# A change to a kernel

A Trainium2 kernel in raw Bass. Each change is traced through the code before it is run; then its result is given, and at the end why.

## The inputs

From the reference program:

~~~python
kernel_name = 'mk_decoder_postln_d1_seqx_r2_418d53'
~~~

The reference program's inputs, by name, type and shape:

~~~text
x: float32 [4, 1024, 512]
ctx_1024: float32 [4, 64, 512]
L0_attn_norm1_w: float32 [512]
L0_attn_norm2_w: float32 [512]
L0_attn_in_proj_w: float32 [2048, 512]
L0_attn_conv_w: float32 [1024, 1, 4]
L0_attn_conv_b: float32 [1024]
L0_attn_x_proj_w: float32 [64, 1024]
L0_attn_dt_proj_w: float32 [1024, 32]
L0_attn_dt_proj_b: float32 [1024]
L0_attn_A_log: float32 [1024, 16]
L0_attn_D: float32 [1024]
L0_attn_out_proj_w: float32 [512, 1024]
L0_attn_w1: float32 [2048, 512]
L0_attn_w2: float32 [2048, 512]
L0_attn_w3: float32 [512, 2048]
L0_xattn_Wq: float32 [512, 512]
L0_xattn_bq: float32 [512]
L0_xattn_Wk: float32 [512, 512]
L0_xattn_bk: float32 [512]
L0_xattn_Wv: float32 [512, 512]
L0_xattn_bv: float32 [512]
L0_xattn_Wo: float32 [512, 512]
L0_xattn_bo: float32 [512]
L0_xattn_w1: float32 [64, 3]
L0_xattn_b1: float32 [64]
L0_xattn_w2: float32 [64, 64]
L0_xattn_b2: float32 [64]
L0_xattn_w3: float32 [1, 64]
L0_xattn_b3: float32 [1]
L0_ffn_W: float32 [512, 512]
L0_ffn_b: float32 [512]
L0_ffn_R: float32 [8, 512]
L0_ffn_A: float32 [8, 16, 512]
L0_ffn_B: float32 [8, 512, 16]
~~~

## The kernel

This version passes the check below. Parts that the changes do not touch are left out, as marked.

~~~python
import numpy as np
import concourse.bass as bass
from concourse import mybir
from contextlib import ExitStack
P = 128
BATCH, SEQ, DM, DI, NS, DTR, DFF = 4, 1024, 512, 1024, 16, 32, 2048
HEADS, KEYS, HID = 16, 64, 64
DK = DM // HEADS
EXPERTS, RANK = 8, 16
CH = 512
CHUNKS = BATCH * SEQ // CH
TT = CH // P
KC = DM // P
JB = DI // P
FB = DFF // P
PAIRS = JB // 2
STEPS = PAIRS * NS
EPS = 1e-5
LOG_T = float(np.log(10.0))
RA = EXPERTS + P
CONSTS = 14
def front(c):
    got = [("turn_in", c)] + [("conv", c, i) for i in range(JB + 2)]
    got += [("proj", c), ("dt", c, 0), ("dt", c, 1), ("sp1", c, 0), ("sp1", c, 1), ("sp2", c, 0), ("sp3", c, 0),
            ("sp2", c, 1), ("sp3", c, 1), ("sp4", c, 0), ("sp4", c, 1), ("du", c, 0)]
    return got
def end_and_front(c):
    got = [("out", c, 0), ("ht", c, 0), ("ht", c, 1), ("ht", c, 2), ("ht", c, 3)]
    nxt = front(c + 1) if c + 1 < CHUNKS else []
    got += nxt[:2] + [("rms", c)] + nxt[2:3] + [("turn_out", c)] + nxt[3:]
    return got
def scan(c):
    got = []
    for p in range(PAIRS):
# ... lines 35 to 46 left out
        elif c + 1 < CHUNKS:
            side[9] = [("norm", c + 1)]
        for n in range(NS):
            got.append(("step", c, p * NS + n))
            got += side.get(n, [])
    return got + [("step", c, STEPS)]
def norm(c, w):
    return [("var", c, w), ("rstd", c, w), ("scale", c, w)]
def swiglu(c):
    got = []
    for g in range(2):
        f = 8 * g
        got += [("h", c, f), ("h", c, f + 1)]
        for i in range(8):
            got += [("hg", c, f + i)] + ([("h", c, f + i + 2)] if i < 6 else [])
        got += [("w3", c, 2 * g), ("w3a", c, 2 * g), ("w3", c, 2 * g + 1), ("w3a", c, 2 * g + 1)]
    return got
def stats(c):
    got = [("sc1", c, 0)]
    for t in range(TT):
        got += [("mx", c, t)]
        for q in range(4):
            got += [("e1", c, t, q)]
            if q == 2 and t + 1 < TT:
                got += [("sc1", c, t + 1)]
    return got + [("ent", c)]
def attention(c):
    got = [("sc2", c, 0), ("e2", c, 0, 0), ("e2", c, 0, 1)]
    for t in range(TT):
        more = t + 1 < TT
        got += [("flip", c, t)] + ([("sc2", c, t + 1)] if more else [])
        got += [("val", c, t)] + ([("e2", c, t + 1, 0)] if more else [])
        got += [("on", c, t)] + [("fl2", c, t)] + ([("e2", c, t + 1, 1)] if more else [])
        got += [("wo", c, t), ("woa", c, t)]
    return got
def mixture(c):
    got = norm(c, 1) + [("turn", c, 1), ("ra", c), ("logits", c), ("base", c, 0), ("top2", c), ("base", c, 1), ("gh", c),
                        ("lora", c), ("fin", c, 0), ("mixed", c, 0), ("base", c, 2), ("fin", c, 1), ("mixed", c, 1),
                        ("base", c, 3), ("fin", c, 2), ("mixed", c, 2), ("fin", c, 3), ("mixed", c, 3)]
    return got + norm(c, 2)
def dense_first(c):
    return swiglu(c) + norm(c, 0) + [("turn", c, 0), ("query", c)] + stats(c)
def dense_of(c):
    b, half = divmod(c, 2)
    got = []
    if half == 1:
        if b:
            got += attention(c - 2) + mixture(c - 2)
        got += dense_first(c - 1)
    elif b:
        got += dense_first(c - 1) + [("mean", c - 1), ("mlp", c - 1), ("clip", c - 1), ("temper", c - 1)]
        got += attention(c - 2) + mixture(c - 2)
    return got
COST = {"h": 7, "hg": 0.5, "w3": 14, "w3a": 1, "var": 3, "rstd": 0.5, "scale": 3, "turn": 4, "query": 14, "sc1": 1, "mx": 2,
        "e1": 3.3, "ent": 1, "mean": 4, "mlp": 5, "clip": 1.5, "temper": 1.5, "sc2": 1, "e2": 3.5, "flip": 2.5, "val": 2,
        "on": 1, "fl2": 2, "wo": 5, "woa": 1, "ra": 4, "logits": 2, "top2": 5, "gh": 1, "lora": 2, "base": 4.5, "fin": 1,
        "mixed": 1}
FRONT_SHARE = 0.12
def merged(mixer, dense):
    def weight(u):
        return 5 if u[0] == "step" else 0 if u[0] in ("z", "zt", "zg") else 3 * FRONT_SHARE
    m_all, d_all = sum(weight(u) for u in mixer) * 0.98, sum(COST[u[0]] for u in dense)
    got, left, m_sum, d_sum = [], list(dense), 0, 0
    for u in mixer:
        got.append(u)
        m_sum += weight(u)
        while left and (d_sum + COST[left[0][0]]) * m_all <= m_sum * d_all:
            d_sum += COST[left[0][0]]
            got.append(left.pop(0))
    return got + left
def whole_plan():
    got = [("norm", 0)] + front(0)
# ... lines 119 to 130 left out
def kv_after(c):
    return ("woa", c, TT - 1)
PLAN = whole_plan()
NO = {}
# ... lines 135 to 140 left out
RING_F, RING_D, LAZY = (0, 1, 2, 3), (4, 5, 6), 7
def bank_uses():
    use, count, at = {}, [0] * 8, {"F": 0, "D": 0}
    def give(key, bank):
        use[key] = (bank, count[bank])
        count[bank] += 1
    def ring(which, key):
        banks = RING_F if which == "F" else RING_D
        give(key, banks[at[which] % len(banks)])
        at[which] += 1
    def decays(c, k):
        for jj in range(2):
            give(("da", c, k, jj), jj)
    for u in PLAN:
        kind, c = u[0], u[1]
# ... lines 156 to 170 left out
        elif kind == "step" and i < STEPS:
            if i == 0:
                decays(c, 0)
            if i + 1 < STEPS:
                decays(c, i + 1)
            if i % NS == 0:
                for jj in range(2):
                    give(("yp", c, i // NS, jj), 2 + jj)
        elif kind == "out":
            for t in range(TT):
                give(("out", c, t), t)
            at["F"] = 0
        elif kind == "turn_out":
            for c4 in range(KC):
                ring("F", ("ft", c, c4))
        elif kind == "h":
            ring("D", ("h1", c, i))
            ring("D", ("h2", c, i))
        elif kind == "w3":
            for tt in range(2):
                ring("D", ("w3", c, i, tt))
        elif kind == "turn":
            for c4 in range(KC):
                ring("D", ("tr", c, i, c4))
        elif kind == "query":
            for c4 in range(KC):
                ring("D", ("q", c, c4))
        elif kind in ("sc1", "sc2"):
            for hf in range(2):
                ring("D", (kind, c, i, hf))
# ... lines 201 to 219 left out
USE = bank_uses()
# ... lines 221 to 223 left out
        kind, c = u[0], u[1]
# ... lines 225 to 241 left out
DW_FIRST, DW_SRC, DW_RELEASE = dense_weights()
DSLOTS, MSLOTS = 4, 4
W_X, W_Z, W_O, W_END = 4, 5, 9, 13
class Chain:
    def __init__(self, eng, sem):
        self.eng, self.sem, self.n = eng, sem, 0
    def link(self, ins):
        self.n += 1
        ins.then_inc(self.sem, 1)
        self.eng.wait_ge(self.sem, self.n)
def decoder_layer(nc, A, out):
    f32 = mybir.dt.float32
    ALU = mybir.AluOpType
    ACT = mybir.ActivationFunctionType
    AX = mybir.AxisListType.X
    ctx = ExitStack()
    with ctx:
        def sb(name, shape):
            return ctx.enter_context(nc.sbuf_tensor(name, shape, f32))
        def sem(name):
            return ctx.enter_context(nc.semaphore(name))
        ident = sb("ident", [P, P])
# ... lines 264 to 269 left out
        def col(n):
            nonlocal o
            o += n
            return cols[:, o - n:o]
        norm1, norm2, bq_c = col(KC), col(KC), col(KC)
        conv_b, d_skip = col(JB), col(JB)
# ... lines 276 to 299 left out
        hb = sb("hb", [P, 4, 2, CH])
# ... lines 301 to 312 left out
        fT = sb("fT", [P, KC, CH])
# ... lines 314 to 347 left out
        ps = ctx.enter_context(nc.psum_tensor("ps", [P, 8, 512], f32))
        bc_dram = nc.dram_tensor("bc_dram", (2, 2 * NS, CH), f32, kind="Internal").ap()
        k_dram = nc.dram_tensor("k_dram", (BATCH, KC, P, KEYS), f32, kind="Internal").ap()
        v_dram = nc.dram_tensor("v_dram", (BATCH, KEYS, DM), f32, kind="Internal").ap()
# ... lines 352 to 356 left out
        S = {n: sem(n) for n in names}
# ... lines 358 to 364 left out
        s = type("Sems", (), S)
        def take(eng, key):
            bank, n = USE[key]
            if n:
                eng.wait_ge(free[bank], n)
            return ps[:, bank]
        def filled(eng, key):
            bank, n = USE[key]
            eng.wait_ge(full[bank], n + 1)
            return ps[:, bank]
        def emptied(eng, key):
            bank, n = USE[key]
            eng.wait_ge(free[bank], n + 1)
        def full_of(key):
            return full[USE[key][0]]
        def free_of(key):
            return free[USE[key][0]]
        def mix_in(eng, c, m):
            n = W_END * c + m
            eng.wait_ge(wm_in[n % MSLOTS], 16 * (n // MSLOTS + 1))
            return wmix[:, n % MSLOTS]
        def dense_in(eng, n):
            eng.wait_ge(wd_in[n % DSLOTS], 16 * (n // DSLOTS + 1))
            return wdf[:, n % DSLOTS]
        def at_least(eng, sem_, value):
            if value > 0:
                eng.wait_ge(sem_, value)
        block = ctx.enter_context(nc.Block())
        @block.sync
        def _(sp):
            for dst, src in ((ident[:, :], A["identity"]), (e64[:, :], A["e64"]), (w_ra[:, :, :], A["w_ra"]),
                             (w_b[:, :], A["w_b"]), (w_dt[:, :], A["w_dt"]), (cols[:, :], A["cols"]),
                             (a_neg[:, :, :], A["a_log"]), (t_w1[:, :], A["t_w1"]), (t_w2[:, 0:HID], A["t_w2"]),
                             (t_w3c[:, :], A["t_w3"]), (t_b[0:HID, 0:1], A["t_b1"]), (t_b[0:HID, 1:2], A["t_b2"]),
                             (t_b[:, 2:3], A["t_b3"].partition_broadcast(P)), (f_sc[:, :], A["f_sc"])):
                sp.dma_start(dst, src).then_inc(s.const_in, 16)
            sp.dma_start(hbf[:, 0:1024], A["ctxT"]).then_inc(s.ctx_in, 16)
            sp.dma_start(u[:, 0:4, :], A["wk"]).then_inc(s.ctx_in, 16)
            sp.dma_start(u[:, 4:8, :], A["wv"]).then_inc(s.ctx_in, 16)
            sp.dma_start(gg[:, 0, :], A["bv"].partition_broadcast(P)).then_inc(s.ctx_in, 16)
# ... lines 405 to 422 left out
            def load_x(c):
                if c == CHUNKS:
                    return
                if c:
                    for c4 in range(KC):
                        filled(sp, ("xt", c - 1, c4))
                    sp.wait_ge(s.ss_ready, c)
                sp.dma_start(xm[:, :, :], A["x"][c // 2, c % 2]).then_inc(s.x_in, 16)
            def load_dense(n):
                if n >= DSLOTS:
                    how, what = DW_RELEASE[n - DSLOTS]
                    if how == "mark":
                        sp.wait_ge(s.mark, what)
                    else:
                        filled(sp, what)
                name, i = DW_SRC[n]
                sp.dma_start(wdf[:, n % DSLOTS], A[name][i]).then_inc(wd_in[n % DSLOTS], 16)
            def load_b(c, k):
                if k >= STEPS:
                    return
                n = c * STEPS + k
                at_least(sp, s.s1_ready, n - 2)
                sp.dma_start(bc[:, 0, k % 3], bc_dram[c % 2, k % NS].partition_broadcast(P)).then_inc(b_in[k % 3], 16)
            def load_c(c, k):
                if k >= STEPS:
                    return
                n = c * STEPS + k
                at_least(sp, s.s3_done, n - 2)
                sp.dma_start(bc[:, 1, k % 3], bc_dram[c % 2, NS + k % NS].partition_broadcast(P)
                             ).then_inc(c_in[k % 3], 16)
# ... lines 453 to 484 left out
            for unit in PLAN:
# ... lines 486 to 520 left out
                elif kind == "scale" and i == 2:
                    sp.wait_ge(s.ln_done, NO[unit] + 1)
                    sp.dma_start(out[b, half], res[:, half, :, :]).then_inc(out_stored[half], 16)
                elif kind == "woa" and i == TT - 1 and half and b + 1 < BATCH:
# ... lines 525 to 528 left out
        def _(pool):
            nc.gpsimd.memset(kbd[:, :, :], 0.0).then_inc(s.zeroed, 1)
            nc.gpsimd.memset(vbd[:, :, :], 0.0).then_inc(s.zeroed, 1)
            nc.gpsimd.memset(sta[:, :, :], 0.0).then_inc(s.zeroed, 1)
            nc.gpsimd.memset(eps_t[:, :], EPS).then_inc(s.zeroed, 1)
            nc.gpsimd.memset(ones_t[:, :], 1.0).then_inc(s.zeroed, 1)
            nc.gpsimd.memset(negs_t[:, :], -1.0).then_inc(s.zeroed, 1)
            nc.gpsimd.memset(zero3[:, :], 0.0).then_inc(s.zeroed, 1)
            nc.gpsimd.memset(t_w2[:, HID:P], 0.0).then_inc(s.zeroed, 1)
            TTn = nc.gpsimd.tensor_tensor
            def times_b(c, k):
                n = c * STEPS + k
                if k % NS == 0:
                    pool.wait_ge(s.dtu_ready, c * PAIRS + k // NS + 1)
                pool.wait_ge(b_in[k % 3], 16 * loads(c, k))
                at_least(pool, s.sum_done, n - 3)
                TTn(hb[:, k % 4], dtu[:, :, :], bc[:, 0, k % 3].unsqueeze(1).broadcast_to([P, 2, CH]), ALU.mult
                    ).then_inc(s.s1_ready, 1)
            def times_c(c, k):
                n = c * STEPS + k
                emptied(pool, ("da", c, k, 0))
                emptied(pool, ("da", c, k, 1))
                if c % 2 == 0:
                    pool.wait_ge(s.st_saved, (c // 2) * STEPS + k + 1)
                pool.wait_ge(c_in[k % 3], 16 * loads(c, k))
                TTn(hb[:, k % 4], hb[:, k % 4], bc[:, 1, k % 3].unsqueeze(1).broadcast_to([P, 2, CH]), ALU.mult
                    ).then_inc(s.s3_done, 1)
            def loads(c, k):
                return c * len(range(k % 3, STEPS, 3)) + k // 3 + 1
            for unit in PLAN:
                kind, c = unit[0], unit[1]
                i = unit[2] if len(unit) > 2 else None
                b, half = divmod(c, 2)
                if kind == "du":
                    emptied(pool, ("dt", c, 2 * i))
                    emptied(pool, ("dt", c, 2 * i + 1))
                    at_least(pool, s.s1_ready, c * STEPS + i * NS)
                    TTn(dtu[:, :, :], dt[:, i % 2], u[:, 2 * i:2 * i + 2], ALU.mult).then_inc(s.dtu_ready, 1)
                elif kind == "step" and i < STEPS:
                    for k in (0, 1, 2) if i == 0 else (i + 2,) if i + 2 < STEPS else ():
                        times_b(c, k)
                    times_c(c, i)
                elif kind == "ht":
                    emptied(pool, ("out", c, i))
                    TTn(res[:, half, i], ht[:, i], res[:, half, i], ALU.add).then_inc(s.res_in, 1)
        @block.scalar
        def _(act):
            A_ = nc.scalar.activation
# ... lines 577 to 579 left out
            ch.link(A_(a_neg[:, :, :], a_neg[:, :, :], ACT.Exp))
            A_(a_neg[:, :, :], a_neg[:, :, :], ACT.Copy, scale=-1.0).then_inc(s.act_consts, 1)
            A_(ln1[:, :], zero3[:, 0:1], ACT.Ln, bias=ones_t[:, 0:1]).then_inc(s.act_consts, 1)
            for c4 in range(KC):
# ... lines 584 to 588 left out
            def decays(c, k):
                p, n = divmod(k, NS)
                for jj in range(2):
                    j = 2 * p + jj
                    if n == 0:
                        emptied(act, ("dt", c, j))
                    key = ("da", c, k, jj)
                    dst = take(act, key)
                    A_(dst, dt[:, p % 2, jj], ACT.Exp, scale=a_neg[:, j, n:n + 1]).then_inc(full_of(key), 1)
            for unit in PLAN:
                kind, c = unit[0], unit[1]
# ... lines 600 to 602 left out
                if kind == "norm":
# ... lines 604 to 609 left out
                    act.wait_ge(s.ss_ready, c + 1)
                    A_(smi[:, 1, :], smi[:, 0, :], ACT.Sqrt, bias=eps_t[:, 0:1], scale=1.0 / DM).then_inc(s.sd_ready, 1)
                elif kind == "turn_in":
                    act.wait_ge(s.rstd_ready, c + 1)
                    for t in range(TT):
                        ins = A_(dgi[:, t], ident[:, :], ACT.Copy, scale=smi[:, 2, t:t + 1])
                    ins.then_inc(s.dg_ready, 1)
                    for c4 in range(KC):
                        key = ("xt", c, c4)
                        A_(xnT[:, c4], filled(act, key), ACT.Copy, scale=norm1[:, c4:c4 + 1]).then_inc(free_of(key), 1)
                elif kind == "conv":
                    if i == 0:
                        at_least(act, s.sum_done, c * STEPS)
                    if i >= 2:
                        j = i - 2
                        act.wait_ge(s.conv_done, c * JB + j + 1)
                        at_least(act, s.u_ready, c * JB + j - 1)
                        A_(th[:, j % 2], acc[:, j % 3], ACT.Tanh).then_inc(s.th_ready, 1)
                    if i < JB:
                        j = i
                        key = ("u", c, j)
                        src = filled(act, key)
                        at_least(act, s.conv_done, c * JB + j - 1)
                        A_(up[:, j % 2, 0:3], halo[:, j] if half else zero3[:, :], ACT.Copy)
                        A_(up[:, j % 2, 3:515], src, ACT.Copy)
                        if half == 0:
                            A_(halo[:, j], src[:, CH - 3:CH], ACT.Copy)
                        at_least(act, s.u_ready, c * JB + j - 2)
                        A_(acc[:, j % 3], src, ACT.Identity, bias=conv_b[:, j:j + 1], scale=conv_w[:, j, 3:4]
                           ).then_inc(free_of(key), 1)
# ... lines 640 to 653 left out
                elif kind == "sp3":
                    bank = USE[("dt", c, i)][0]
                    act.wait_ge(s.w_ready, no + 1)
                    act.wait_ge(s.t_ready, no + 1)
                    A_(ps[:, bank], spw[:, i % 2], ACT.Ln, bias=ones_t[:, 0:1]).then_inc(s.l_ready, 1)
                elif kind == "step" and i < STEPS:
                    if i == 0:
                        decays(c, 0)
                    if i + 1 < STEPS:
                        decays(c, i + 1)
                    p, n = divmod(i, NS)
                    if half == 0:
                        emptied(act, ("da", c, i, 0))
                        emptied(act, ("da", c, i, 1))
                        A_(state[:, 2 * p:2 * p + 2, n], hb[:, i % 4, :, CH - 1], ACT.Copy).then_inc(s.st_saved, 1)
                    if n == 0:
                        for jj in range(2):
                            key = ("yp", c, p, jj)
                            dst = take(act, key)
                            A_(dst, u[:, 2 * p + jj], ACT.Copy, scale=d_skip[:, 2 * p + jj:2 * p + jj + 1]
                               ).then_inc(full_of(key), 1)
                elif kind == "zt":
                    src = filled(act, ("z", c, i))
                    if i:
                        emptied(act, ("z", c, i - 1))
                    elif c:
                        emptied(act, ("z", c - 1, JB - 1))
                    A_(zt[:, :], src, ACT.Tanh, scale=0.5).then_inc(s.zt_ready, 1)
                elif kind == "ht":
                    emptied(act, ("out", c, i))
                    if i == 0 and c:
                        for c4 in range(KC):
                            filled(act, ("q", c - 1, c4))
                    A_(fT[:, i], ht[:, i], ACT.Square, accum_out=smo[:, 0, i:i + 1]).then_inc(s.ss2_ready, 1)
                elif kind == "rms":
                    act.wait_ge(s.ss2_ready, TT * (c + 1))
                    A_(smo[:, 1, :], smo[:, 0, :], ACT.Sqrt, bias=eps_t[:, 0:1], scale=1.0 / DM).then_inc(s.sd2_ready, 1)
                    act.wait_ge(s.rstd2_ready, c + 1)
                    for t in range(TT):
                        ins = A_(dgo[:, t], ident[:, :], ACT.Copy, scale=smo[:, 2, t:t + 1])
                    ins.then_inc(s.dg2_ready, 1)
                elif kind == "turn_out":
                    for c4 in range(KC):
                        key = ("ft", c, c4)
                        A_(fT[:, c4], filled(act, key), ACT.Copy, scale=norm2[:, c4:c4 + 1]).then_inc(free_of(key), 1)
                elif kind == "hg":
                    src = filled(act, ("h1", c, i))
                    if no >= 2:
                        emptied(act, ("h2", c, i - 2) if i >= 2 else ("h2", c - 1, FB - 2 + i))
                    A_(t1[:, i % 2], src, ACT.Tanh, scale=0.5).then_inc(s.t1_ready, 1)
                elif kind == "var":
                    act.wait_ge(s.ln_var, no + 1)
# ... lines 706 to 712 left out
                elif kind == "turn":
                    dst = fT if i == 0 else qT[:, :, half * CH:(half + 1) * CH]
                    for c4 in range(KC):
                        key = ("tr", c, i, c4)
                        A_(dst[:, c4], filled(act, key), ACT.Copy).then_inc(free_of(key), 1)
                elif kind == "query":
                    for c4 in range(KC):
# ... lines 720 to 722 left out
                elif kind == "e1":
                    t, q = i, unit[3]
                    hf, pw = q // 2, q % 2
                    if q == 0:
                        act.wait_ge(s.mx_ready, NO[("mx", c, t)] + 1)
                    if t == 0 and q == 0:
                        at_least(act, s.ent_done, c)
                    key = ("sc1", c, t, hf)
                    bank = ps[:, USE[key][0]].rearrange("p (h k) -> p h k", k=KEYS)
                    if pw:
                        act.wait_ge(s.e1_done, 2 * NO[("mx", c, t)] + hf + 1)
                    for h in range(8):
                        acc_h = se[:, pw, t, 8 * hf + h:8 * hf + h + 1]
# ... lines 736 to 750 left out
                elif kind == "clip":
                    act.wait_ge(s.tm_dve, b + 1)
                    A_(tmp16[:, 3], tmp16[:, 3], ACT.Exp, scale=-1.0).then_inc(s.tm_act, 1)
                elif kind == "e2":
                    t, hf = i, unit[3]
# ... lines 756 to 771 left out
                elif kind == "fl2":
                    if i:
                        filled(act, ("wo", c, i - 1))
                    key = ("f2", c, i)
                    A_(oT, filled(act, key), ACT.Copy).then_inc(free_of(key), 1)
                elif kind == "logits":
                    act.wait_ge(s.gl_ready, no + 1)
                    A_(gate[:, 0], gate[:, 0], ACT.Exp).then_inc(s.ge_ready, 1)
                elif kind == "lora":
                    key = ("gt", c)
                    A_(ghT, filled(act, key), ACT.Copy).then_inc(free_of(key), 1)
        @block.vector
        def _(dve):
            V = nc.vector
            ch = Chain(dve, s.dve_self)
            def bcast(ap, n):
                return ap.unsqueeze(len(ap.shape)).broadcast_to([*ap.shape, n])
            dve.wait_ge(s.const_in, 16 * CONSTS)
            V.tensor_scalar(conv_b, conv_b, 0.5, None, ALU.mult)
            V.tensor_copy(t_w3[:, :], t_w3c[:, :].broadcast_to([HID, P])).then_inc(s.dve_consts, 1)
            V.tensor_scalar(conv_w, conv_w, 0.5, None, ALU.mult).then_inc(s.dve_consts, 1)
            dve.wait_ge(s.ctx_in, 64)
            for b in range(BATCH):
                dve.wait_ge(s.kv_full, KC + b + 1)
                V.tensor_tensor(hbf[0:KEYS, 2048 + b * 512:2048 + b * 512 + 512], ps[0:KEYS, 4 + b], gg[0:KEYS, 0, :],
                                ALU.add).then_inc(s.v_out, 1)
            dve.wait_ge(s.act_consts, 2)
            dve.wait_ge(s.dve_consts, 2)
            dve.wait_ge(s.zeroed, 8)
            dve.wait_ge(s.kv_stored, 16 * 2 * BATCH)
            def total(c, k):
                n = c * STEPS + k
                p = k // NS
                dve.wait_ge(s.s3_done, n + 1)
                if k % NS == 0:
                    filled(dve, ("yp", c, p, 0))
                    filled(dve, ("yp", c, p, 1))
                else:
                    dve.wait_ge(s.sum_done, n)
                V.tensor_tensor(ps[:, 2:4], ps[:, 2:4], hb[:, k % 4], ALU.add).then_inc(s.sum_done, 1)
            for unit in PLAN:
                kind, c = unit[0], unit[1]
                i = unit[2] if len(unit) > 2 else None
                b, half = divmod(c, 2)
                no = NO[unit]
                if kind == "norm":
                    dve.wait_ge(s.sd_ready, c + 1)
                    V.reciprocal(smi[:, 2, :], smi[:, 1, :]).then_inc(s.rstd_ready, 1)
                elif kind == "conv":
                    if 1 <= i <= JB:
                        j = i - 1
                        emptied(dve, ("u", c, j))
                        for tap in (2, 1, 0):
                            ins = V.scalar_tensor_tensor(acc[:, j % 3], up[:, j % 2, tap:tap + CH],
                                                         conv_w[:, j, tap:tap + 1], acc[:, j % 3], ALU.mult, ALU.add)
                            if tap:
                                ch.link(ins)
# ... lines 829 to 839 left out
                elif kind == "sp4":
# ... lines 841 to 844 left out
                    ch.link(V.scalar_tensor_tensor(bank, bank, ln1[:, 0:1], spw[:, i % 2], ALU.subtract, ALU.subtract))
                    V.tensor_tensor(dt[:, (i // 2) % 2, i % 2], bank, spe[:, i % 2], ALU.add).then_inc(free_of(key), 1)
                elif kind == "step":
                    if i < STEPS:
                        n = c * STEPS + i
                        p, nn = divmod(i, NS)
                        dve.wait_ge(s.s1_ready, n + 1)
                        if half and i == 0:
                            dve.wait_ge(s.st_saved, (b + 1) * STEPS)
                        for jj in range(2):
                            key = ("da", c, i, jj)
                            src = filled(dve, key)
                            j = 2 * p + jj
                            first = state[:, j, nn:nn + 1] if half else 0.0
                            V.tensor_tensor_scan(hb[:, i % 4, jj], src, hb[:, i % 4, jj], first, ALU.mult, ALU.add
                                                 ).then_inc(free_of(key), 1)
                    if i:
                        total(c, i - 1)
                        if i % NS == 0:
                            p = i // NS - 1
                            dve.wait_ge(s.sum_done, c * STEPS + i)
                            for jj in range(2):
                                key = ("yp", c, p, jj)
                                emptied(dve, ("z", c, 2 * p + jj))
                                V.scalar_tensor_tensor(u[:, 2 * p + jj], ps[:, 2 + jj], 0.5, gg[:, jj], ALU.mult, ALU.mult
                                                       ).then_inc(free_of(key), 1)
                elif kind == "zg":
                    key = ("z", c, i)
                    dve.wait_ge(s.zt_ready, no + 1)
                    V.scalar_tensor_tensor(gg[:, i % 2], zt[:, :], 1.0, ps[:, USE[key][0]], ALU.add, ALU.mult
                                           ).then_inc(free_of(key), 1)
                elif kind == "ht":
                    key = ("out", c, i)
                    if i == 0:
                        dve.wait_ge(s.xr_in, 16 * (c + 1))
                    V.tensor_tensor(ht[:, i], filled(dve, key), res[:, half, i], ALU.add).then_inc(free_of(key), 1)
                elif kind == "rms":
                    dve.wait_ge(s.sd2_ready, c + 1)
# ... lines 883 to 892 left out
                elif kind == "w3a":
# ... lines 894 to 898 left out
                    for tt in range(2):
                        key = ("w3", c, i, tt)
                        src = filled(dve, key)
                        t = 2 * (i % 2) + tt
                        V.tensor_tensor(res[:, half, t], src, res[:, half, t], ALU.add).then_inc(free_of(key), 1)
                elif kind == "var":
                    last = {0: ("w3", c, 3, 1), 1: ("wo", c, TT - 1), 2: ("mx", c, TT - 1)}[i]
# ... lines 906 to 917 left out
                elif kind == "mx":
                    T = TT * half + i
# ... lines 920 to 923 left out
                    if i >= 2:
                        for hf in range(2):
                            emptied(dve, ("sc1", c, i - 2, hf))
                    V.tensor_scalar(nm1[:, i % 2], mxs[:, T], -DK ** -0.5, None, ALU.mult).then_inc(s.mx_ready, 1)
                elif kind == "ent":
                    for t in range(2, TT):
# ... lines 930 to 932 left out
                    ch.link(V.tensor_tensor(se[:, 1], se[:, 1], se[:, 0], ALU.mult))
                    V.tensor_tensor(ents[:, TT * half:TT * half + TT], se[:, 1], se[:, 0], ALU.mult).then_inc(s.ent_done, 1)
                elif kind == "mean":
                    dve.wait_ge(s.kv_loaded, 96 * (b + 1))
# ... lines 937 to 941 left out
                    V.tensor_reduce(sta[:, 2, :], ents[:, :, :].rearrange("p t h -> p h t"), AX, ALU.add)
                    V.tensor_reduce(ks[:, 0, :], kbd[:, :, :], AX, ALU.add).then_inc(s.kb_sum, 1)
                    ch.link(V.tensor_tensor(ks[:, 1, :], qs[:, 0, :], qs[:, 1, :], ALU.add))
                    dve.wait_ge(s.kb_sum, b + 1)
# ... lines 946 to 955 left out
                elif kind == "temper":
                    dve.wait_ge(s.tm_act, 4 * b + 4)
                    V.tensor_scalar(ftv[:, 0], tmp16[:, 3], 0.5, None, ALU.mult).then_inc(free_of(("mlp", c)), 1)
                    ch.link(V.tensor_scalar(ftv[:, 1], tmp16[:, 3], -0.5, None, ALU.mult))
                    V.tensor_tensor(nm2[:, :, :], mxs[:, :, :], ftv[:, 1].unsqueeze(1).broadcast_to([P, 8, HEADS]), ALU.mult
# ... lines 961 to 974 left out
                elif kind == "woa":
                    key = ("wo", c, i)
                    V.tensor_tensor(res[:, half, i], filled(dve, key), res[:, half, i], ALU.add).then_inc(free_of(key), 1)
                elif kind in ("logits", "top2", "gh"):
                    G = [gate[:, m] for m in range(6)]
                    rank = rank_w.unsqueeze(1).broadcast_to([P, TT, EXPERTS])
                    views = [ps[:, USE[("ra", c, hf)][0]].rearrange("p (t x) -> p t x", t=2) for hf in range(2)]
                    def each(ap):
                        return bcast(ap, EXPERTS)
# ... lines 984 to 1012 left out
                    else:
                        for hf in range(2):
                            key = ("ra", c, hf)
                            h = views[hf][:, :, EXPERTS:RA].rearrange("p t (e r) -> p t e r", e=EXPERTS)
                            V.tensor_tensor(gh[:, 2 * hf:2 * hf + 2].rearrange("p t (e r) -> p t e r", e=EXPERTS), h,
                                            bcast(G[1][:, 2 * hf:2 * hf + 2], RANK), ALU.mult).then_inc(free_of(key), 1)
                elif kind == "mixed":
                    key = ("mx", c, i)
                    V.tensor_tensor(res[:, half, i], filled(dve, key), res[:, half, i], ALU.add).then_inc(free_of(key), 1)
        @block.tensor
        def _(pe):
            M = nc.tensor.matmul
            turn = nc.tensor.transpose
            def group(dst, pairs, start=True, stop=True):
                for n, (a, b) in enumerate(pairs):
                    ins = M(dst, a, b, start=start and n == 0, stop=stop and n == len(pairs) - 1)
                return ins
# ... lines 1030 to 1043 left out
            for unit in PLAN:
# ... lines 1045 to 1047 left out
                if kind == "turn_in":
                    pe.wait_ge(s.dg_ready, c + 1)
                    for c4 in range(KC):
                        key = ("xt", c, c4)
                        dst = take(pe, key)
                        for t in range(TT):
                            ins = M(dst[:, t * P:(t + 1) * P], xm[:, t, c4 * P:(c4 + 1) * P], dgi[:, t], start=True, stop=True)
                        ins.then_inc(full_of(key), 1)
                elif kind == "conv" and i < JB or kind == "z":
                    key = ("u" if kind == "conv" else "z", c, i)
# ... lines 1058 to 1061 left out
                    dst = take(pe, key)
                    group(dst, [(wi[:, i % 2, ci], xnT[:, ci]) for ci in range(KC)]).then_inc(full_of(key), 1)
                elif kind == "proj":
                    key = ("x", c)
                    wx = mix_in(pe, c, W_X).rearrange("p (j m) -> p j m", j=JB)
                    dst = take(pe, key)
                    for j in range(JB):
                        pe.wait_ge(s.u_ready, c * JB + j + 1)
                        ins = M(dst, wx[:, j], u[:, j], start=j == 0, stop=j == JB - 1)
                    ins.then_inc(full_of(key), 1)
                elif kind == "dt":
                    key = ("dt", c, i)
                    if i == 0:
                        emptied(pe, ("x", c))
                    dst = take(pe, key)
                    M(dst, w_dt[0:64, i * P:(i + 1) * P], proj[0:64, :], start=True, stop=True).then_inc(full_of(key), 1)
                elif kind == "out":
                    dst = [take(pe, ("out", c, t)) for t in range(TT)]
                    for j in range(JB):
                        wo = mix_in(pe, c, W_O + j // 2).rearrange("p (j d) -> p j d", j=2)[:, j % 2]
                        emptied(pe, ("yp", c, j // 2, j % 2))
                        for t in range(TT):
                            ins = M(dst[t], u[:, j, t * P:(t + 1) * P], wo, start=j == 0, stop=j == JB - 1)
                            if j == JB - 1:
                                ins.then_inc(full_of(("out", c, t)), 1)
                            elif j % 2 and t == TT - 1:
                                ins.then_inc(s.o_used, 1)
                elif kind == "turn_out":
                    pe.wait_ge(s.dg2_ready, c + 1)
                    for c4 in range(KC):
                        key = ("ft", c, c4)
                        dst = take(pe, key)
                        for t in range(TT):
                            ins = M(dst[:, t * P:(t + 1) * P], ht[:, t, c4 * P:(c4 + 1) * P], dgo[:, t], start=True, stop=True)
                        ins.then_inc(full_of(key), 1)
                elif kind == "h":
                    if i == 0:
                        for c4 in range(KC):
                            emptied(pe, ("ft", c, c4))
                    wi = dense_in(pe, DW_FIRST[unit])
                    for m in range(2):
                        key = (f"h{m + 1}", c, i)
                        dst = take(pe, key)
                        group(dst, [(wi[:, (m * KC + ci) * P:(m * KC + ci + 1) * P], fT[:, ci]) for ci in range(KC)]
                              ).then_inc(full_of(key), 1)
                elif kind == "w3":
                    keys = [("w3", c, i, tt) for tt in range(2)]
                    dst = [take(pe, key) for key in keys]
                    for f in range(8):
                        wi = dense_in(pe, DW_FIRST[unit] + f // 2)
                        emptied(pe, ("h2", c, 8 * (i // 2) + f))
                        for tt in range(2):
                            t = 2 * (i % 2) + tt
                            ins = M(dst[tt], hmf[:, f, t * P:(t + 1) * P], wi[:, (f % 2) * 512:(f % 2) * 512 + 512],
                                    start=f == 0, stop=f == 7)
                            if f == 7:
                                ins.then_inc(full_of(keys[tt]), 1)
                            elif f % 2 and tt:
                                ins.then_inc(s.mark, 1)
                elif kind == "turn":
                    pe.wait_ge(s.ln_done, NO[("scale", c, i)] + 1)
                    for c4 in range(KC):
                        key = ("tr", c, i, c4)
                        dst = take(pe, key)
                        for t in range(TT):
                            ins = turn(dst[:, t * P:(t + 1) * P], res[:, half, t, c4 * P:(c4 + 1) * P], ident[:, :])
                        ins.then_inc(full_of(key), 1)
                elif kind == "query":
                    for c4 in range(KC):
                        emptied(pe, ("tr", c, 0, c4))
                    wq = [dense_in(pe, DW_FIRST[unit] + m).rearrange("p (c m) -> p c m", c=2) for m in range(2)]
                    for c4 in range(KC):
                        key = ("q", c, c4)
                        dst = take(pe, key)
                        group(dst, [(wq[ci // 2][:, ci % 2, c4 * P:(c4 + 1) * P], fT[:, ci]) for ci in range(KC)]
                              ).then_inc(full_of(key), 1)
                elif kind in ("sc1", "sc2"):
                    if kind == "sc1" and i == 0:
# ... lines 1140 to 1142 left out
                    T = TT * half + i
                    for hf in range(2):
                        key = (kind, c, i, hf)
                        dst = take(pe, key)
                        for m in range(2):
                            c4 = 2 * hf + m
                            ins = M(dst[:, m * 256:(m + 1) * 256], qT[:, c4, T * P:(T + 1) * P], kbd[:, c4], start=True, stop=True)
                        ins.then_inc(full_of(key), 1)
                elif kind == "mlp":
                    key = ("mlp", c)
# ... lines 1153 to 1161 left out
                    pe.wait_ge(s.tm_act, 4 * b + 3)
                    M(dst[:, 96:96 + HEADS], t_w3[:, :], tmp16[0:HID, 2], start=True, stop=True).then_inc(full_of(key), 1)
                elif kind == "flip":
                    for hf in range(2):
                        emptied(pe, ("sc2", c, i, hf))
                    src = eb[:, i % 2].rearrange("p h k -> p (h k)")
                    for hf in range(2):
                        key = ("fl", c, i, hf)
                        dst = take(pe, key)
                        for m in range(4):
                            ins = turn(dst[:, m * P:(m + 1) * P], src[:, (4 * hf + m) * P:(4 * hf + m + 1) * P], ident[:, :])
                        ins.then_inc(full_of(key), 1)
                elif kind == "val":
                    for hf in range(2):
# ... lines 1176 to 1178 left out
                    for m in range(8):
                        ins = M(dst[:, m * 64:(m + 1) * 64], at[:, m * P:(m + 1) * P], vbd[:, m], start=True, stop=True)
                    ins.then_inc(full_of(key), 1)
                elif kind == "fl2":
                    emptied(pe, ("va", c, i))
                    key = ("f2", c, i)
                    dst = take(pe, key)
                    for c4 in range(KC):
                        ins = turn(dst[:, c4 * P:(c4 + 1) * P], on[:, c4 * P:(c4 + 1) * P], ident[:, :])
                    ins.then_inc(full_of(key), 1)
                elif kind == "wo":
                    emptied(pe, ("f2", c, i))
# ... lines 1191 to 1195 left out
                    group(dst, [(oT[:, c4 * P:(c4 + 1) * P], wo[c4 // 2][:, c4 % 2]) for c4 in range(KC)], start=False
                          ).then_inc(full_of(key), 1)
                elif kind == "ra":
                    for c4 in range(KC):
                        emptied(pe, ("tr", c, 1, c4))
                    for hf in range(2):
                        key = ("ra", c, hf)
                        dst = take(pe, key)
                        for tt in range(2):
                            T = TT * half + 2 * hf + tt
                            ins = group(dst[:, tt * 256:tt * 256 + RA],
                                        [(qT[:, ci, T * P:(T + 1) * P], w_ra[:, ci]) for ci in range(KC)])
                        ins.then_inc(full_of(key), 1)
                elif kind == "base":
                    n = DW_FIRST[("base", c, 0)]
                    wb = [dense_in(pe, n + m).rearrange("p (c d) -> p c d", c=2) for m in range(2)]
                    dst = take(pe, ("mx", c, i))
                    T = TT * half + i
# ... lines 1214 to 1216 left out
                elif kind == "lora":
# ... lines 1218 to 1221 left out
                    for t in range(TT):
                        ins = turn(dst[:, t * P:(t + 1) * P], gh[:, t], ident[:, :])
                    ins.then_inc(full_of(key), 1)
                elif kind == "fin":
                    key = ("mx", c, i)
                    if i == 0:
                        emptied(pe, ("gt", c))
                    M(ps[:, USE[key][0]], ghT[:, i * P:(i + 1) * P], w_b[:, :], start=False, stop=True
                      ).then_inc(full_of(key), 1)
def build(nc, arrays, out_shape):
    A = {n: nc.dram_tensor(f"in_{n}", a.shape, mybir.dt.float32, kind="ExternalInput").ap()
         for n, a in arrays.items()}
    A["x"] = A["x"].rearrange("b (h t p) d -> b h p t d", h=2, p=P)
    out = nc.dram_tensor("out_0", out_shape, mybir.dt.float32, kind="ExternalOutput").ap()
    decoder_layer(nc, A, out.rearrange("b (h t p) d -> b h p t d", h=2, p=P))
def lay_out(i):
    a = {k: np.asarray(v) for k, v in i.items()}
    m, x, f = "L0_attn_", "L0_xattn_", "L0_ffn_"
    def lhs(w):
        return w.T.reshape(-1, P, w.shape[0]).transpose(1, 0, 2)
    def blocks(w):
        return w.reshape(w.shape[0] // P, P, w.shape[1] // P, P).transpose(0, 3, 2, 1)
    def column(v):
        return v.reshape(-1, P).T
    def halves(w):
        return lhs(w).reshape(P, 2, 1024).transpose(1, 0, 2)
# ... lines 1248 to 1251 left out
    rank = np.tile(np.arange(EXPERTS, 0, -1, dtype=f32), (P, 1))
# ... lines 1253 to 1270 left out
    got = {
        "x": a["x"], "identity": np.eye(P, dtype=f32), "e64": e64, "w_x": w_x.reshape(P, 1024),
        "w_dt": w_dt, "w_ra": lhs(ra),
        "w_b": a[f + "B"].transpose(0, 2, 1).reshape(P, DM),
        "cols": cols, "a_log": a[m + "A_log"].reshape(JB, P, NS).transpose(1, 0, 2),
        "t_w1": a[x + "w1"].T, "t_w2": a[x + "w2"].T, "t_w3": a[x + "w3"].T, "t_b1": a[x + "b1"].reshape(HID, 1),
# ... lines 1277 to 1283 left out
def kernel(**inputs):
    import concourse.bacc as bacc
    from concourse.bass_utils import run_bass_kernel_spmd
    arrays = lay_out(inputs)
    nc = bacc.Bacc("TRN2", target_bir_lowering=False, num_devices=1)
    build(nc, arrays, inputs["x"].shape)
    r = run_bass_kernel_spmd(nc, [{f"in_{k}": v for k, v in arrays.items()}], core_ids=[0])
    return r.results[0]["out_0"]
~~~

## The check

Each version is built for the chip and then run in the instruction-level simulator with its race detector on. The run must end, and the outputs must be finite and agree with the reference within bounds. A version can fail by a data race, a semaphore race, a deadlock, NaN or inf, wrong values, a read of memory that it has not written, or a refusal by the build. The simulator fills memory that was never written with NaN and refuses most reads of bytes that still belong to an earlier tile.

## Change 1, to the kernel above

~~~diff
--- before.py
+++ after.py
@@ -389,6 +389,12 @@
         def at_least(eng, sem_, value):
             if value > 0:
                 eng.wait_ge(sem_, value)
+        def summed(eng, n):
+            c, k = divmod(n, STEPS)
+            if k % NS == NS - 1:
+                filled(eng, ("yp", c, k // NS, 1))
+            else:
+                eng.wait_ge(s.sum_done, n // NS * (NS - 1) + n % NS + 1)
         block = ctx.enter_context(nc.Block())
         @block.sync
         def _(sp):
@@ -541,7 +547,8 @@
                 if k % NS == 0:
                     pool.wait_ge(s.dtu_ready, c * PAIRS + k // NS + 1)
                 pool.wait_ge(b_in[k % 3], 16 * loads(c, k))
-                at_least(pool, s.sum_done, n - 3)
+                if n >= 4:
+                    summed(pool, n - 4)
                 TTn(hb[:, k % 4], dtu[:, :, :], bc[:, 0, k % 3].unsqueeze(1).broadcast_to([P, 2, CH]), ALU.mult
                     ).then_inc(s.s1_ready, 1)
             def times_c(c, k):
@@ -619,7 +626,8 @@
                         A_(xnT[:, c4], filled(act, key), ACT.Copy, scale=norm1[:, c4:c4 + 1]).then_inc(free_of(key), 1)
                 elif kind == "conv":
                     if i == 0:
-                        at_least(act, s.sum_done, c * STEPS)
+                        if c:
+                            summed(act, c * STEPS - 1)
                     if i >= 2:
                         j = i - 2
                         act.wait_ge(s.conv_done, c * JB + j + 1)
@@ -666,12 +674,6 @@
                         emptied(act, ("da", c, i, 0))
                         emptied(act, ("da", c, i, 1))
                         A_(state[:, 2 * p:2 * p + 2, n], hb[:, i % 4, :, CH - 1], ACT.Copy).then_inc(s.st_saved, 1)
-                    if n == 0:
-                        for jj in range(2):
-                            key = ("yp", c, p, jj)
-                            dst = take(act, key)
-                            A_(dst, u[:, 2 * p + jj], ACT.Copy, scale=d_skip[:, 2 * p + jj:2 * p + jj + 1]
-                               ).then_inc(full_of(key), 1)
                 elif kind == "zt":
                     src = filled(act, ("z", c, i))
                     if i:
@@ -799,16 +801,6 @@
             dve.wait_ge(s.dve_consts, 2)
             dve.wait_ge(s.zeroed, 8)
             dve.wait_ge(s.kv_stored, 16 * 2 * BATCH)
-            def total(c, k):
-                n = c * STEPS + k
-                p = k // NS
-                dve.wait_ge(s.s3_done, n + 1)
-                if k % NS == 0:
-                    filled(dve, ("yp", c, p, 0))
-                    filled(dve, ("yp", c, p, 1))
-                else:
-                    dve.wait_ge(s.sum_done, n)
-                V.tensor_tensor(ps[:, 2:4], ps[:, 2:4], hb[:, k % 4], ALU.add).then_inc(s.sum_done, 1)
             for unit in PLAN:
                 kind, c = unit[0], unit[1]
                 i = unit[2] if len(unit) > 2 else None
@@ -858,12 +850,14 @@
                             first = state[:, j, nn:nn + 1] if half else 0.0
                             V.tensor_tensor_scan(hb[:, i % 4, jj], src, hb[:, i % 4, jj], first, ALU.mult, ALU.add
                                                  ).then_inc(free_of(key), 1)
-                    if i:
-                        total(c, i - 1)
-                        if i % NS == 0:
-                            p = i // NS - 1
-                            dve.wait_ge(s.sum_done, c * STEPS + i)
-                            for jj in range(2):
+                    if i and i % NS == 0:
+                        p = i // NS - 1
+                        for jj in range(2):
+                            j = 2 * p + jj
+                            yp = filled(dve, ("yp", c, p, jj))
+                            ins = V.scalar_tensor_tensor(yp, u[:, j], d_skip[:, j:j + 1], yp, ALU.mult, ALU.add)
+                        ch.link(ins)
+                        for jj in range(2):
                                 key = ("yp", c, p, jj)
                                 emptied(dve, ("z", c, 2 * p + jj))
                                 V.scalar_tensor_tensor(u[:, 2 * p + jj], ps[:, 2 + jj], 0.5, gg[:, jj], ALU.mult, ALU.mult
@@ -1075,6 +1069,19 @@
                         emptied(pe, ("x", c))
                     dst = take(pe, key)
                     M(dst, w_dt[0:64, i * P:(i + 1) * P], proj[0:64, :], start=True, stop=True).then_inc(full_of(key), 1)
+                elif kind == "step" and i:
+                    k = i - 1
+                    p, n = divmod(k, NS)
+                    for jj in range(2):
+                        key = ("yp", c, p, jj)
+                        dst = take(pe, key) if n == 0 else ps[:, 2 + jj]
+                        if jj == 0:
+                            pe.wait_ge(s.s3_done, c * STEPS + k + 1)
+                        ins = M(dst, ident[:, :], hb[:, k % 4, jj], start=n == 0, stop=n == NS - 1)
+                        if n == NS - 1:
+                            ins.then_inc(full_of(key), 1)
+                    if n < NS - 1:
+                        ins.then_inc(s.sum_done, 1)
                 elif kind == "out":
                     dst = [take(pe, ("out", c, t)) for t in range(TT)]
                     for j in range(JB):
~~~

### Trace

1. The hunks, in diff order.
- `summed(eng, n)`: a new helper that waits on `full` of the `yp` bank for the last state of a pair, or else on `s.sum_done`.
- Pool `times_b`: the wait `n - 3` on `sum_done` becomes `summed(pool, n - 4)`; it guards `hb[:, k % 4]`.
- ACT `conv`, i == 0: the wait `c * STEPS` becomes `summed(act, c * STEPS - 1)`.
- ACT `step`: the writes of `d_skip * u` into the `yp` banks 2 and 3, their `take` and their `full` increments are removed.
- DVE: `total`, with its waits on `s3_done`, `yp` and `sum_done` and its add over `ps[:, 2:4]`, is removed.
- DVE `step`, i a multiple of 16: `d_skip * u` is added into `yp`, then `ch.link`, then the old gating.
- PE `step`: an identity matmul of `hb[:, k % 4, jj]` into bank 2 + jj; increments of `sum_done` or `full`.

2. Does the `sum_done` arithmetic match its increments? PAIRS = 4, NS = 16, STEPS = 64. PE increments once per step for state indices 0 to 14, on the jj = 1 matmul, and not for index 15. For n = 0 the threshold is 0*15+0+1 = 1; for n = 14 it is 15; for n = 16 it is 15+0+1 = 16, the first increment of pair 1. For n = 64 (chunk 1), 4*15+1 = 61, after 60 increments in chunk 0. For n = 15, `filled` on `("yp", c, 0, 1)` is used. The counts agree at each place.

3. Does one increment cover both halves of `hb`? The wait names only the jj = 1 matmul. The Trainium skill's TensorE page says matmuls start and end in program order, so the jj = 0 matmul, issued before, has finished reading `hb[:, k % 4, 0]`. That closes it for `sum_done` and for `full[3]`.

4. Slot reuse in `hb`. At step i = 0 Pool runs k = 0, 1, 2 without a wait in chunk 0. At i = 1, k = 3 has n = 3, again none. At i = 2, k = 4 waits for `summed(pool, 0)`, threshold 1, raised by PE at unit step 1 after `s3_done` reaches 1. Slot 0 is then free. Middle trip: n = 19 waits for n = 15, so `full[3]` of pair 0, raised by PE at step 16; Pool issues it at i = 17. Chunk edge: chunk 1 with k = 3 waits for n = 63, raised at step 64 of chunk 0. The old bound, `sum_done >= n - 3`, expressed the same reader, so each slot keeps its guard.

5. Who else touches `hb[:, k % 4]` when PE reads it? Pool's `times_c` writes it in place and increments `s3_done`; PE waits for `c * STEPS + k + 1`, which is that instruction. Before it, the scan is ordered through `emptied(pool, ("da", c, k, 0))` and its jj = 1 twin, and ACT's state copy through `st_saved`. The next write is step 4's `times_b`. No unordered pair remains among these accesses.

6. PSUM claim. `take(pe, ("yp", c, p, jj))` at n == 0 waits for `free[2 + jj]` at its prior use count, just as ACT's removed `take` did. PE reaches it at unit step p*16+1; `yp(p-1)` was released by DVE at step p*16. Until then PE touches bank 2 or 3 only in its own previous group. `start=n == 0` clears the bits of that bank, `stop` comes at n = 15, and the banks differ for jj = 0 and 1, so neither group clears the other's bits. The printed `decays` writes come from ACT into banks 0 and 1. The sum starts by overwrite, so the dropped seed is not needed.

7. Are the matmul operands legal? `ident` is [128, 128], `hb[:, k % 4, jj]` is [128, 512] in SBUF, and the output is 512 fp32, one 2 KiB bank. The product is ident.T @ hb, which is hb. `ident` arrives with `const_in`; PE's start lines are left out, yet `turn_in` cannot run before `dg_ready`, and ACT builds `dgi` from `ident`. PE takes that wait before any step, which orders the load.

8. DVE at step 16. `filled(dve, ("yp", c, 0, 0))` waits for the stopping matmul of bank 2, then the instruction reads u (SBUF), `d_skip` as a [P, 1] scalar, and one PSUM tensor, writing fp32 PSUM. One PSUM input is allowed. The jj = 1 turn waits for `full[3]`. PE cannot enter either bank until `free`, which the gating instruction raises, so there is no collision.

9. Only the jj = 1 add is linked; can the gating of jj = 0 read bank 2 early? The Trainium skill says a same-engine read after write needs a semaphore or one intervening DVE op. `ch.link(ins)` waits for the second add's completion, and DVE is strict FIFO with the jj = 0 add before it. Both the wait and an intervening instruction stand between writer and reader. The gating overwrites `u[:, 2p + jj]` after the same wait, so the add's read of u is over as well.

10. What went with the removed waits? DVE no longer waits for `s3_done`, but each scan keeps `s1_ready >= n + 1`, which covers Pool's `du` reads of u and dt, and keeps `filled` of `da`, which covers ACT's dt reads. `emptied(dve, ("z", ...))` still guards gg. ACT no longer reads u in steps. `full[2]` and `full[3]` rise once per `yp` use as before, now from PE, so later counts hold.

11. ACT at the next `conv` waits for `full[3]` of the last pair. Its matmul follows all others that read `hb`, and `s3_done` was awaited before it, so anything sharing those bytes is ordered behind Pool too. Placement of those buffers is in left-out lines.

12. Deadlock? At unit step i PE waits for `s3_done` of i - 1. Pool's part of i - 1 needs DVE and ACT parts of step i - 1 or earlier. At step 16 DVE needs PE's matmul for k = 15, which needs Pool's `times_c(15)` at step 15. Pool at step 17 needs PE's step 16. Every edge points to the same or an earlier unit, with no pair pointing at each other inside one unit. The last trip is `("step", c, 64)`, where PE handles k = 63 and DVE gates pair 3; `out` then waits for `emptied` of `yp`. SP's load calls are left out, but DVE formerly waited for `s3_done` of i - 1 at this very unit.

13. Values: seed plus sum becomes sum plus `d_skip * u`, with the same 0.5 and gg factors; only fp32 rounding order moves. `scan`, `bank_uses` and `load_mix` are partly unseen and no verdict rests on them.

14. Forecast: no fault follows from the printed lines. The riskiest new access is DVE's read-modify-write of banks 2 and 3 beside PE's accumulation, closed by `filled(dve, ("yp", c, p, jj))` before it and `take(pe, key) if n == 0` after it. The version is expected to pass.

Verdict before the run: it passes the check (chance of passing: 87 in 100).

### Result

The version deadlocked.

~~~text
DeadlockException: Deadlock detected!
simulate(): machine quiescent with 34 timeline(s) still parked — deadlock:
  core 0 I-15758: parked on SemWait { wait: SyncWait { sync_type: semaphore, id: 160, ant_name: Some("full2"), wait_mode: sem_ge_imm, wait_value: Some(16), wait_reg: None }, receive_overhead_ns: 7 }
  core 0 I-22238: parked on SemWait { wait: SyncWait { sync_type: semaphore, id: 170, ant_name: Some("free4"), wait_mode: sem_ge_imm, wait_value: Some(11), wait_reg: None }, receive_overhead_ns: 29 }
  core 0 I-3904: parked on SemWait { wait: SyncWait { sync_type: semaphore, id: 161, ant_name: Some("full3"), wait_mode: sem_ge_imm, wait_value: Some(14), wait_reg: None }, receive_overhead_ns: 35 }
[cut]
~~~

## Trying a fix

The cut message parks three waits. Recounted with likely left-out uses, `free4` 11 is PE in `("h", 0, 14)`, claiming bank 4 after `("h1", 0, 13)`; `full2` 16 is DVE and `full3` 14 Pool, awaiting `("yp", 1, 1, 0)` and `("yp", 1, 1, 1)`, filled at step 32. `swiglu` puts `h` 14 before `hg` 13, which frees that bank. With step 32 between, DVE waits there for PE, while PE waits for DVE's later `hg` 13. The new `elif kind == "step" and i:` on PE closes the cycle; step 12's claim about earlier units is false. PE claims must depend only on the same or earlier units. Reordering covers every `h`; moving sums would not. `base` 1 likely claims a bank that later `gh` frees, so it moves too.

~~~diff
--- before.py
+++ after.py
@@ -57,7 +57,6 @@
     for g in range(2):
         f = 8 * g
-        got += [("h", c, f), ("h", c, f + 1)]
         for i in range(8):
-            got += [("hg", c, f + i)] + ([("h", c, f + i + 2)] if i < 6 else [])
+            got += [("h", c, f + i), ("hg", c, f + i)]
         got += [("w3", c, 2 * g), ("w3a", c, 2 * g), ("w3", c, 2 * g + 1), ("w3a", c, 2 * g + 1)]
     return got
@@ -81,5 +80,5 @@
     return got
 def mixture(c):
-    got = norm(c, 1) + [("turn", c, 1), ("ra", c), ("logits", c), ("base", c, 0), ("top2", c), ("base", c, 1), ("gh", c),
+    got = norm(c, 1) + [("turn", c, 1), ("ra", c), ("logits", c), ("base", c, 0), ("top2", c), ("gh", c), ("base", c, 1),
                         ("lora", c), ("fin", c, 0), ("mixed", c, 0), ("base", c, 2), ("fin", c, 1), ("mixed", c, 1),
                         ("base", c, 3), ("fin", c, 2), ("mixed", c, 2), ("fin", c, 3), ("mixed", c, 3)]
~~~

Each `hg` now precedes the next `h`, and `gh` precedes `base` 1, so PE's printed claims no longer await later units. The order of bank claims and of weight uses stays the same, so `USE` counts and dense loads should hold. `merged` may move dense units among the steps, and left-out releases, perhaps of `fl` or of loads by SP, could hide another forward wait. Those unseen lines are the main risk. Chance of passing: 82 in 100.

The patched version passed the check.

The pass supports the `h`/`hg` cycle and its cure, though the line that frees `h1` is among those left out; the patched version was not run on a chip. The `base` 1 hunk rests on a left-out ring line and was not tested alone. The forecast's "PE's printed claims no longer await later units" goes too far: releases such as those of `sc1` and `fl` are left out. "PE claims must depend only on the same or earlier units" is too strict: a claim may await a later unit if the engine that serves it gets there without waiting for PE. Given up: the plan's lead of the next `h` over `hg`.

## Why change 1 failed

The rule comes from the code: each engine walks `PLAN` in order, so a wait on a later unit is safe only if the engine that serves it can get there.

The passing kernel had the same forward wait, but its PE had no work in the `step` units, so the steps between `h` 14 and `hg` 13 went on.

A chip would hang too (not run): the Trainium skill's hang page lists unsatisfiable semaphore waits as a cause.

The trace in hindsight. Step 12 went wrong: "Every edge points to the same or an earlier unit". It examined the step units' own edges among Pool, DVE, ACT and PE, and assumed that PE always reaches `elif kind == "step" and i`. PE's dense units in the same queue were not visited. `take(pe, key)` in the `h` branch, `RING_D` = (4, 5, 6), the two `ring("D", ...)` calls under `h` and the order in `swiglu` were all printed. Counting the four uses of two `h` units over three banks would have shown the wait.

Step 4 says that the old bound "expressed the same reader"; the old reader was DVE's `total`, the new one is PE's matmul. That move ties slot release to PE's progress. Step 14 fell with step 12. Step 13's "no verdict rests on them" is false as well: freedom from deadlock rests on `bank_uses`, and its printed D-ring lines decide the matter. The `sum_done` counts of step 2 and the slot order of step 4 hold on recount.

To carry over. When work moves onto an in-order engine queue, check every existing wait of that queue, not only those of the new work, for one that is met by a later plan unit. For a bank ring, count the uses issued before the first release against the number of banks.
